# A change to a kernel

A Trainium2 kernel in raw Bass for eight cores. Each change is traced through the code before it is run; then its result is given, and at the end why.

## The inputs

From the reference program:

~~~python
kernel_name = 'mk_seq_postln_d1_jaxref_2048_bd54ba'
def setup_inputs(seed: int = 0):
    np.random.seed(seed)
    _w = jnp.asarray
    def _L0_attn_setup():
        import jax, jax.numpy as jnp
        import numpy as np
        B, T, D = (4, 2048, 2048)
        HS, NH, NG = (128, 16, 4)
        R = NH // NG
        key = jax.random.key(seed)
        ks = jax.random.split(key, 8)
        s = 0.02
        return {'x': jax.random.normal(ks[0], (B, T, D), dtype=jnp.float32), 'WQ': jax.random.normal(ks[1], (HS * NH, D), dtype=jnp.float32) * s, 'bQ': jax.random.normal(ks[2], (HS * NH,), dtype=jnp.float32) * s, 'WK': jax.random.normal(ks[3], (HS * NG, D), dtype=jnp.float32) * s, 'bK': jax.random.normal(ks[4], (HS * NG,), dtype=jnp.float32) * s, 'WV': jax.random.normal(ks[5], (HS * NG, D), dtype=jnp.float32) * s, 'bV': jax.random.normal(ks[6], (HS * NG,), dtype=jnp.float32) * s, 'proj': jax.random.normal(ks[7], (HS * NH, D), dtype=jnp.float32) * s}
    _L0_attn_in = _L0_attn_setup()
    def _L0_ffn_setup():
        import jax, jax.numpy as jnp
        import numpy as np
        HIDDEN = 2048
        INTER = 5632
        B, S = (2, 2048)
        def _ternary(key, shape):
            return jax.random.randint(key, shape, -1, 2).astype(jnp.float32)
        key = jax.random.key(seed)
        ks = jax.random.split(key, 7)
        x = jax.random.normal(ks[0], (B, S, HIDDEN), dtype=jnp.float32)
        gate_w = _ternary(ks[1], (INTER, HIDDEN))
        up_w = _ternary(ks[2], (INTER, HIDDEN))
        down_w = _ternary(ks[3], (HIDDEN, INTER))
        gate_s = jax.random.uniform(ks[4], (INTER,), minval=0.01, maxval=0.1, dtype=jnp.float32)
        up_s = jax.random.uniform(ks[5], (INTER,), minval=0.01, maxval=0.1, dtype=jnp.float32)
        down_s = jax.random.uniform(ks[6], (HIDDEN,), minval=0.01, maxval=0.1, dtype=jnp.float32)
        return {'x': x, 'gate_w': gate_w, 'up_w': up_w, 'down_w': down_w, 'gate_s': gate_s, 'up_s': up_s, 'down_s': down_s}
    _L0_ffn_in = _L0_ffn_setup()
    _d = {
        "L0_attn_x": _L0_attn_in["x"],
        "L0_attn_WQ": _L0_attn_in["WQ"],
        "L0_attn_bQ": _L0_attn_in["bQ"],
        "L0_attn_WK": _L0_attn_in["WK"],
        "L0_attn_bK": _L0_attn_in["bK"],
        "L0_attn_WV": _L0_attn_in["WV"],
        "L0_attn_bV": _L0_attn_in["bV"],
        "L0_attn_proj": _L0_attn_in["proj"],
        "L0_ffn_gate_w": _L0_ffn_in["gate_w"],
        "L0_ffn_up_w": _L0_ffn_in["up_w"],
        "L0_ffn_down_w": _L0_ffn_in["down_w"],
        "L0_ffn_gate_s": _L0_ffn_in["gate_s"],
        "L0_ffn_up_s": _L0_ffn_in["up_s"],
        "L0_ffn_down_s": _L0_ffn_in["down_s"],
    }
    _x0 = _d["L0_attn_x"]
    _d["L0_attn_x"] = jax.random.normal(jax.random.fold_in(jax.random.key(seed), 1), (2, 4096, 2048), dtype=_x0.dtype)
    del _x0
    return _d
~~~

## The kernel

This version passes the check below. Parts that the changes do not touch are left out, as marked.

~~~python
import math
import numpy as np
import ml_dtypes
import concourse.bass as bass
import concourse.mybir as mybir
from concourse.bass_utils import run_bass_kernel_spmd
F32 = mybir.dt.float32
BF16 = mybir.dt.bfloat16
AF = mybir.ActivationFunctionType
OP = mybir.AluOpType
AX = mybir.AxisListType
D = 2048
CT = 16
DQ = 512
T = 4096
NQ = 1024
NT = 8
IT = 44
HI = 6
EPS = 1e-5
RSQ = math.sqrt(128.0)
NEG = -1.0e30
BASE = 16512
KB = 1024
class Prog:
# ... lines 26 to 31 left out
    def sem(self, name):
        if name not in self.sems:
            self.sems[name] = self.nc.alloc_semaphore(name)
            self.cnt[name] = 0
        return name
    def op(self, eng, fn, waits=(), inc=True):
        name = self.sem(self.own[eng]) if inc else None
        self.q[eng].append((fn, [w for w in waits if w is not None], name, 1))
        if not inc:
            return None
        self.cnt[name] += 1
        return (name, self.cnt[name])
    def pe(self, fn, waits=(), inc=False):
        return self.op("tensor", fn, waits, inc)
    def ve(self, fn, waits=(), inc=True):
        return self.op("vector", fn, waits, inc)
    def se(self, fn, waits=(), inc=True):
        return self.op("scalar", fn, waits, inc)
    def dma(self, eng, fn, sem, waits=()):
        name = self.sem(sem)
        self.q[eng].append((fn, [w for w in waits if w is not None], name, 16))
        self.cnt[name] += 16
        return (name, self.cnt[name])
    def wait(self, eng, waits):
        self.q[eng].append((None, [w for w in waits if w is not None], None, 0))
    def emit(self):
        with self.nc.Block() as blk:
            for eng, items in self.q.items():
                def body(e, items=items):
                    seen = {}
                    for fn, waits, name, k in items:
                        for s, v in waits:
                            if seen.get(s, 0) < v:
                                e.wait_ge(self.sems[s], v)
                                seen[s] = v
                        if fn is not None:
                            ins = fn(e)
                            if name is not None:
                                ins.then_inc(self.sems[name], k)
                start = {"sync": blk.sync, "gpsimd": blk.gpsimd, "scalar": blk.scalar,
                                 "tensor": blk.tensor, "vector": blk.vector}[eng]
                start(body)
def build_program():
    nc = bass.Bass("TRN2", target_bir_lowering=False)
    def din(name, shape, dt=F32):
        return nc.dram_tensor(name, shape, dt, kind="ExternalInput").ap()
    xT = din("xT", [NT, 128, CT, 512])
    xq = din("xq", [NT, 128, D])
    wkd = din("wkd", [128, CT, DQ])
    wknd = din("wknd", [128, 4, D])
    wvd = din("wvd", [128, CT, DQ])
    wqd = din("wqd", [CT, 128, 4, DQ])
    prd = din("prd", [4, 4, 128, 4, 512])
    gud = din("gud", [IT, 128, 2, CT, 128])
    dnd = din("dnd", [4, 11, 128, 4, 512])
    bkd = din("bkd", [128, 4])
    bqd = din("bqd", [128, 4, 4])
    bqr = din("bqr", [4, DQ])
    bvr = din("bvr", [1, DQ])
    gsd = din("gsd", [128, IT])
    usd = din("usd", [128, IT])
    dsd = din("dsd", [1, D])
    mskd = din("mskd", [128, 512], BF16)
    idbd = din("idbd", [128, 128], BF16)
    outd = nc.dram_tensor("outd", [NQ, D], F32, kind="ExternalOutput").ap()
    x1fd = nc.dram_tensor("x1fd", [NQ, D], F32, kind="Internal").ap()
    out_r = outd.rearrange("(q p) o -> q p o", p=128)
    x1f_r = x1fd.rearrange("(q p) o -> q p o", p=128)
    x1f_c = x1fd.rearrange("(q p) o -> p q o", p=128)
    def sb(name, shape, dt, kb):
        return nc.alloc_sbuf_tensor_at(name, [128] + shape, dt, offset=BASE + int(kb * KB))
    kT = [sb("kT%d" % j, [4, 512], BF16, 80 + 8 * j) for j in range(HI)]
    vv = [sb("vv%d" % j, [4, 512], BF16, kb) for j, kb in enumerate((84, 92, 100, 108, 116, 124, 16, 20))]
    wkn = sb("wkn", [4, D], BF16, 0)
    qw = sb("qw", [CT, 256], BF16, 24)
    wk = sb("wk", [CT, DQ], BF16, 0)
    wv = sb("wv", [CT, DQ], BF16, 64)
    wqs = sb("wqs", [CT, DQ], BF16, 152)
    xown = sb("xown", [CT, 512], BF16, 16)
    xown4 = [sb("xown4", [CT, 128], BF16, 192), sb("xown5", [CT, 128], BF16, 196)]
    xch = [sb("xch%d" % i, [CT, 512], BF16, kb) for i, kb in enumerate((32, 48, 128))]
    XB = [0, 1, 2, 1, 0, 1, 0, 1]
    stg = [sb("stg%d" % i, [4, 512], F32, 168 + 8 * i) for i in range(3)]
    pjs = sb("pjs", [4, D], BF16, 128)
    qT = sb("qT", [4, NQ], BF16, 144)
    qn = sb("qn", [DQ], BF16, 205)
    LSC = sb("lsc", [4, 512], F32, 24)
    LPP = [sb("lpp0", [4, 512], BF16, 184), sb("lpp1", [3, 512], BF16, 188)]
    LZN = sb("lzn", [512], BF16, 191)
    USC = sb("usc_", [8, 512], F32, 152)
    UPP = sb("upp", [8, 512], BF16, 184)
    UZN = sb("uzn", [512], BF16, 78)
    x1b = sb("x1b", [D], BF16, 74)
    y1 = [sb("y1%d" % i, [D], F32, kb) for i, kb in enumerate((168, 176, 152, 160))]
    pt = [sb("pt%d" % i, [4, 128], BF16, 192 + i) for i in range(4)]
    zT = [sb("zT%d" % i, [4, 128], BF16, 196 + i) for i in range(4)]
    x1T = [sb("x1T0", [CT, 512], BF16, 0), sb("x1T1", [CT, 512], BF16, 16)]
    gu = [sb("gu%d" % i, [2, CT, 128], BF16, 32 + 8 * i) for i in range(4)]
    hT = [sb("hT0", [IT, 512], BF16, 64), sb("hT1", [IT, 512], BF16, 108)]
    dT = [sb("dT%d" % i, [4, 512], BF16, 152 + 4 * i) for i in range(8)]
    sil = [sb("sil%d" % i, [512], F32, 200 + 2 * i) for i in range(2)]
    y2 = sb("y2", [NT, D], F32, 0)
    x1r = sb("x1r", [NT, 512], F32, 184)
    x1n = sb("x1n", [128], F32, 205.5)
    dsb = [sb("dsb0", [512], F32, 200), sb("dsb1", [512], F32, 202)]
    bvb = sb("bvb", [DQ], F32, 200)
    bqb = sb("bqb", [DQ], F32, 202)
    msk = sb("msk", [512], BF16, 204)
    o = 206.0
    def small(name, shape, dt=F32, size=4):
        nonlocal o
        t = sb(name, shape, dt, o)
        o += -(-math.prod(shape) * size // 32) * 32 / KB
        return t
    gsc = small("gsc", [IT])
    usc = small("usc", [IT])
    bkc = small("bkc", [4])
    bkh = small("bkh", [4, 2], BF16, 2)
    qb = small("qb", [2])
    bqc = small("bqc", [4])
    bq16 = small("bq16", [4, 4])
    idb = small("idb", [128], BF16, 2)
    mx = small("mx", [2, 8])
    nmx = small("nmx", [NT])
# ... lines 156 to 158 left out
    mv = small("mv", [2, 2])
    ve_ = small("vpe", [2])
    lnv = small("lnv", [2])
    rstd = small("rstd", [2])
    st2 = sb("st2", [NT, 5, 6], F32, 204)
    mv2 = sb("mv2", [NT, 2], F32, 205)
    lv2 = sb("lv2", [NT, 3], F32, 205.25)
    assert o <= 207.8
    bank = [nc.alloc_psum_tensor("pb%d" % i, [128, 512], F32) for i in range(8)]
    bankb = [b[:].bitcast(BF16) for b in bank]
    P = Prog(nc)
    bf = [None] * 8
    t_wk, t_wv = [None] * CT, [None] * CT
    t_x = [[None] * CT for _ in range(NT)]
    def load_piece(dst, src, lo, hi, sem, table, waits=()):
        tk = P.dma("gpsimd", lambda e: e.dma_start(out=dst[:, lo:hi, :], in_=src[:, lo:hi, :]),
                   sem, waits)
        for ct in range(lo, hi):
            table[ct] = tk
    def load_x(j, waits):
        for p in range(4):
            load_piece(xch[XB[j]], xT[j], 4 * p, 4 * p + 4, "x%d_%d" % (XB[j], p), t_x[j],
                       waits if p == 0 else ())
    cuts0 = [0, 2, 4, 8, 12, 14, 16]
    for p, (lo, hi) in enumerate(zip(cuts0, cuts0[1:])):
        load_piece(wk, wkd, lo, hi, "wk%d" % p, t_wk)
        load_piece(xch[0], xT[0], lo, hi, "xa%d" % p, t_x[0])
    load_x(1, [t_wk[8]])
    for p in range(4):
        load_piece(wv, wvd, 4 * p, 4 * p + 4, "wv%d" % p, t_wv, [t_x[0][15]])
    load_x(2, [t_wv[7]])
    t_c = {}
    def const(nm, dst, src, waits=()):
        t_c[nm] = P.dma("sync", lambda e: e.dma_start(out=dst, in_=src), "c_" + nm, waits)
    const("bkc", bkc[:], bkd)
    const("bvb", bvb[:], bvr.broadcast_to([128, DQ]), [t_x[0][4]])
    const("bqr", stg[0][:], bqr.unsqueeze(0).broadcast_to([128, 4, DQ]), [t_x[1][15]])
    for nm, dst, src in (("bq16", bq16[:], bqd), ("idb", idb[:], idbd), ("msk", msk[:], mskd),
                         ("gsc", gsc[:], gsd), ("usc", usc[:], usd)):
        const(nm, dst, src)
    t_bqc = None
    t_stg = [None, None, None]
    t_wq, t_pj = [None] * CT, [None] * 16
    fold_q = []
    def stage(src, table, i, dst, b, gate=None):
        tl = P.dma("sync", lambda e: e.dma_start(out=stg[b][:], in_=src), "stg%d" % b,
                   [t_stg[b], gate])
        fold_q.append((b, tl, table, i, dst))
    def fold():
        b, tl, table, i, dst = fold_q.pop(0)
        t1 = P.ve(lambda e: e.tensor_add(stg[b][:, 0:2, :], stg[b][:, 0:2, :], stg[b][:, 2:4, :]),
                  [tl])
        t_stg[b] = table[i] = P.ve(
            lambda e: e.tensor_add(dst, stg[b][:, 0, :], stg[b][:, 1, :]), [t1])
        return b
    n_wq = n_pj = 0
    def stage_wq(b, gate=None):
        nonlocal n_wq
        i = n_wq
        n_wq += 1
        stage(wqd[i], t_wq, i, wqs[:, i, :], b, gate)
    def stage_pj(b):
        nonlocal n_pj
        i = n_pj
        n_pj += 1
        g, c = i % 4, i // 4
        stage(prd[g, c], t_pj, i, pjs[:, g, c * 512:(c + 1) * 512], b)
    def folds_wq(n):
        for _ in range(n):
            b = fold()
            if n_wq < CT:
                stage_wq(b)
            else:
                stage_pj(b)
    def folds_pj(n):
        for _ in range(n):
            b = fold()
            if n_pj < 16 and b < 2:
                stage_pj(b)
    t_kT = [[None] * 4 for _ in range(NT)]
    t_vv = [None] * 32
    t_own = [None] * 6
    t_qT = [None] * NT
    t_kv = [None] * NT
    def evac_k(j, dq, bk, tm):
        t_kT[j][dq] = bf[bk] = P.se(lambda e: e.activation(
            out=kT[j][:, dq, :], in_=bank[bk][:], func=AF.Identity,
            bias=bkc[:, dq:dq + 1]), [tm, t_c["bkc"]])
    def evac_v(j, sv, bk, tm):
        t_vv[j * 4 + sv] = bf[bk] = P.ve(lambda e: e.tensor_add(
            vv[j][:, sv, :], bank[bk][:], bvb[:]), [tm, t_c["bvb"]])
    def mm_k(j, dq, ct, bk, waits, inc):
        return P.pe(lambda e: e.matmul(
            bank[bk][:], wk[:, ct, dq * 128:(dq + 1) * 128], xch[XB[j]][:, ct, :],
            start=(ct == 0), stop=(ct == CT - 1)), waits, inc)
    def mm_v(j, sv, ct, bk, waits, inc):
        return P.pe(lambda e: e.matmul(
            bank[bk][:], xch[XB[j]][:, ct, sv * 128:(sv + 1) * 128], wv[:, ct, :],
            start=(ct == 0), stop=(ct == CT - 1)), waits, inc)
    def k_group(j, dq, bk):
        for ct in range(CT):
            tm = mm_k(j, dq, ct, bk, [t_x[j][ct], bf[bk] if ct == 0 else None], ct == CT - 1)
        evac_k(j, dq, bk, tm)
    def v_group(j, sv, bk):
        for ct in range(CT):
            tm = mm_v(j, sv, ct, bk, [t_wv[ct], t_x[j][ct], bf[bk] if ct == 0 else None], ct == CT - 1)
        evac_v(j, sv, bk, tm)
        t_kv[j] = tm
    def own_copy(j):
        dst = xown[:, :, j * 128:(j + 1) * 128] if j < 4 else xown4[j - 4][:]
        t_own[j] = P.ve(lambda e: e.tensor_copy(dst, xch[XB[j]][:, :, 0:128]),
                        [t_x[j][ct] for ct in range(CT)])
    def k_outer(j, cuts, b0):
        for lo, hi in zip(cuts, cuts[1:]):
            for dq in range(4):
                for ct in range(lo, hi):
                    tm = mm_k(j, dq, ct, b0 + dq, [t_wk[ct], t_x[j][ct]], ct == CT - 1)
                if hi == CT:
                    evac_k(j, dq, b0 + dq, tm)
    def v_outer(j, b0):
        for lo in range(0, CT, 4):
            for sv in range(4):
                for ct in range(lo, lo + 4):
                    tm = mm_v(j, sv, ct, b0 + sv, [t_wv[ct], bf[b0 + sv] if ct == 0 else None],
                              ct == CT - 1)
                if lo + 4 == CT:
                    evac_v(j, sv, b0 + sv, tm)
        t_kv[j] = tm
        own_copy(j)
    def q_batch():
        for ct in range(CT):
            for dq in range(4):
                tm = P.pe(lambda e, ct=ct, dq=dq: e.matmul(
                    bank[dq][:], wqs[:, ct, dq * 128:(dq + 1) * 128], xown[:, ct, :],
                    start=(ct == 0), stop=(ct == CT - 1)),
                    [t_wq[ct], t_own[3], bf[dq]] if ct == 0 else [t_wq[ct]], ct == CT - 1)
                if ct == CT - 1:
                    t_qT[0] = bf[dq] = P.se(lambda e, dq=dq: e.activation(
                        out=qT[:, dq, 0:512], in_=bank[dq][:], func=AF.Identity,
                        bias=bqc[:, dq:dq + 1]), [tm, t_bqc])
        for i in range(1, 4):
            t_qT[i] = t_qT[0]
    t_qn = [None] * NT
    t_qn_free = None
    t_bqb = None
    def q_tile(i, bk):
        src = xown4[i - 4][:] if i < 6 else xch[XB[i]][:, :, 0:128]
        for ct in range(CT):
            tm = P.pe(lambda e, ct=ct: e.matmul(
                bank[bk][:], src[:, ct, :], wqs[:, ct, :],
                start=(ct == 0), stop=(ct == CT - 1)),
                [bf[bk], t_wq[CT - 1], t_own[5]] if ct == 0 else (), ct == CT - 1)
        if i > 5:
            t_kv[i] = tm
        t_qn[i] = bf[bk] = P.ve(lambda e: e.tensor_add(qn[:], bank[bk][:], bqb[:]),
                                [tm, t_bqb, t_qn_free])
    def q_turn(i, bk):
        nonlocal t_qn_free
        for dq in range(4):
            tm = P.pe(lambda e, dq=dq: e.transpose(
                bankb[bk][:, dq * 128:(dq + 1) * 128], qn[:, dq * 128:(dq + 1) * 128],
                idb[:]), [bf[bk], t_qn[i], t_c["idb"]] if dq == 0 else (), dq == 3)
        t_qn_free = tm
        t_qT[i] = bf[bk] = P.se(lambda e: e.activation(
            out=qT[:, :, i * 128:(i + 1) * 128],
            in_=bankb[bk][:, 0:512].rearrange("p (d t) -> p d t", d=4), func=AF.Copy), [tm])
    k_outer(0, cuts0, 0)
    k_outer(1, [0, 4, 8, 12, 16], 4)
    v_outer(0, 0)
    stage_wq(1, t_wv[15])
    stage_wq(2)
    t_wkn = None
    for j in range(1, HI):
        if 1 < j < 5:
            u = (None, None, 1, 0, 3)[j]
            load_x(j + 1, [t_kv[u], t_own[u]])
        if j > 1:
            for dq in range(4):
                k_group(j, dq, dq)
        tk = t_kT[j][3]
        if j == 1:
            v_outer(1, 4)
        else:
            for sv in range(4):
                v_group(j, sv, 4 + sv)
            own_copy(j)
        if j == 1:
            t = P.ve(lambda e: e.tensor_add(stg[0][:, 0:2, :], stg[0][:, 0:2, :], stg[0][:, 2:4, :]),
                     [t_c["bqr"]])
            t_bqc = P.ve(lambda e: e.tensor_reduce(bqc[:], bq16[:], axis=AX.X, op=OP.add),
                         [t_c["bq16"]])
            t_bqb = t_stg[0] = P.ve(
                lambda e: e.tensor_add(bqb[:], stg[0][:, 0, :], stg[0][:, 1, :]), [t])
            stage_wq(0)
        if j < 5:
            folds_wq([0, 3, 4, 4, 5][j])
        if j == 5:
            load_x(6, [t_kv[4], t_own[4], t_wq[14]])
            load_x(7, [t_kv[5], t_own[5]])
            t_wkn = [P.dma("gpsimd", lambda e, h=h: e.dma_start(
                out=wkn[:, 2 * h:2 * h + 2, :], in_=wknd[:, 2 * h:2 * h + 2, :]), "wkn%d" % h, [tk])
                for h in range(2)]
            q_batch()
            q_tile(5, 5)
    order = [3, 2, 1, 0, 7, 6, 5, 4]
    place = {i: m for m, i in enumerate(order)}
    S_BANKS, T_BANKS, Z_BANK = [2, 3], [4, 5, 7], 6
    ns = nt = npt = 0
    t_sc = {}
    t_pp = {}
    t_zn_free = None
# ... lines 370 to 375 left out
    t_qw = t_qb = None
    t1 = P.ve(lambda e: e.tensor_copy(bkh[:, :, 0], bkc[:]), [t_c["bkc"]])
    t_bkh = P.ve(lambda e: e.tensor_sub(bkh[:, :, 1], bkc[:], bkh[:, :, 0]), [t1])
    t_qw2 = []
    def query_keys():
        nonlocal t_qw, t_qb
        for i in (6, 7):
            for g in range(4):
                tm = P.pe(lambda e, i=i, g=g: e.matmul(
                    bank[6][:, 2 * (i - HI):2 * (i - HI) + 2], qT[:, g, i * 128:(i + 1) * 128],
                    bkh[:, g, :], start=(g == 0), stop=(g == 3)),
                    [bf[6], t_bkh, t_qT[6], t_qT[7]] if i == 6 and g == 0 else (), i == 7 and g == 3)
        t_qb = bf[6] = P.ve(lambda e: e.tensor_reduce(
            qb[:], bank[6][:, 0:4].rearrange("p (i h) -> p i h", i=2), axis=AX.X, op=OP.add), [tm])
        for h in range(8):
            bk = (0, 1, 7)[h % 3]
            for d in (2 * h, 2 * h + 1):
                for g in range(4):
                    tm = P.pe(lambda e, d=d, g=g, bk=bk: e.matmul(
                        bank[bk][:, (d % 2) * 256:(d % 2 + 1) * 256],
                        wkn[:, g, d * 128:(d + 1) * 128], qT[:, g, HI * 128:NQ],
                        start=(g == 0), stop=(g == 3)),
                        [bf[bk], *t_wkn, t_qT[6], t_qT[7]] if d % 2 == 0 and g == 0 else (),
                        d % 2 == 1 and g == 3)
            dst = qw[:, 2 * h:2 * h + 2, :].rearrange("p d t -> p (d t)")
            if h % 2 == 0:
                t_a = bf[bk] = P.se(lambda e, dst=dst, bk=bk: e.activation(
                    out=dst, in_=bank[bk][:], func=AF.Copy), [tm, t_sc["l"]])
            else:
                t_b = bf[bk] = P.ve(lambda e, dst=dst, bk=bk: e.tensor_copy(dst, bank[bk][:]),
                                    [tm, t_sc["l"]])
        t_qw = t_a
        t_qw2.append(t_b)
# ... lines 409 to 420 left out
    def sc_of(i):
        return (USC, "u") if i > 3 else (LSC, "l")
    def pp_of(i):
        return (UPP, "u") if i > 3 else (LPP[(3 - i) % 2], (3 - i) % 2)
    buf1 = [0, 1, 0, 1, 0, 1, 2, 3]
    def load_xq(m):
        i, b = order[m], buf1[m]
        w = [t_st1[order[m - 2]], t_x1b[order[m - 2]]] if 2 <= m < 6 else ([t_stg[b]] if m < 2 else [t_exp[4][-1]])
        t_xq[i] = P.dma("sync", lambda e: e.dma_start(out=y1[b][:], in_=xq[i]), "xq%d" % b,
                        [t for t in w if t is not None])
    def scores(i):
        nonlocal ns
        b = place[i] % 2
        buf, key = sc_of(i)
        for c in [c for c in range(i, -1, -1) if c < HI] + [c for c in range(i, -1, -1) if c >= HI]:
            bk = S_BANKS[ns % 2]
            ns += 1
            if c < HI:
                for dq in range(4):
                    tm = P.pe(lambda e, c=c, dq=dq, bk=bk: e.matmul(
                        bank[bk][:], qT[:, dq, i * 128:(i + 1) * 128], kT[c][:, dq, :],
                        start=(dq == 0), stop=(dq == 3 and c < i)),
                        [bf[bk], t_qT[i], t_kT[c][3]] if dq == 0 else (), dq == 3 and c < i)
            else:
                for ct in range(CT):
                    tm = P.pe(lambda e, c=c, ct=ct, bk=bk: e.matmul(
                        bank[bk][:], qw[:, ct, (i - HI) * 128:(i - HI + 1) * 128], xch[XB[c]][:, ct, :],
                        start=(ct == 0), stop=(ct == CT - 1 and c < i)),
                        [bf[bk], t_qw, *t_qw2, t_x[c][15]] if ct == 0 else (), ct == CT - 1 and c < i)
            if c == i:
                tm = P.pe(lambda e, bk=bk: e.matmul(
                    bank[bk][:], idb[:], msk[:], start=False, stop=True), [t_c["msk"], t_c["idb"]], True)
            tv = bf[bk] = P.ve(lambda e, c=c, bk=bk: e.tensor_scalar(
                out=buf[:, i - c, :], in0=bank[bk][:],
                scalar1=qb[:, i - HI:i - HI + 1] if c >= HI else 0.0, scalar2=None,
                op0=OP.add, op1=OP.max, accum_out=mx[:, b, c:c + 1]),
                [tm, t_sc.get(key), t_qb if c >= HI else None])
        tn = P.ve(lambda e: e.tensor_reduce(
            nmx[:, i:i + 1], mx[:, b, 0:i + 1], axis=AX.X, op=OP.max, negate=True), [tv])
        t_nm[i] = tn
        t_last_sc[i] = tm
    def softmax(i):
        buf, key = sc_of(i)
        pb, pkey = pp_of(i)
        tn = t_nm[i]
        n = i + 1
        cuts = [(0, (n + 1) // 2, 0), ((n + 1) // 2, n, 1)] if n > 2 else [(0, n, 0)]
        te = []
        for lo, hi, h in cuts:
            te.append(P.se(lambda e, lo=lo, hi=hi, h=h: e.activation(
                out=pb[:, lo:hi, :], in_=buf[:, lo:hi, :], func=AF.Exp,
                bias=nmx[:, i:i + 1], scale=1.0, accum_out=sm[:, i, h:h + 1]), [tn, t_pp.get(pkey)]))
        t_sc[key] = te[-1]
        t_exp[i] = [te[0] if p < cuts[0][1] else te[-1] for p in range(n)]
# ... lines 475 to 477 left out
        bk = T_BANKS[nt % len(T_BANKS)]
# ... lines 479 to 491 left out
    def turn_ahead(i):
        turned[i] = [turn_p(i, c) for c in range(i, max(i - 3, -1), -1)]
    def values(i, hooks=None):
        hooks = hooks or {}
        cs = list(range(i, -1, -1))
        ready = dict(enumerate(turned.get(i, [])))
        for m in range(len(cs) + 2):
            if m < len(cs) and m not in ready:
                ready[m] = turn_p(i, cs[m])
            if m >= 2:
                c = cs[m - 2]
                r, tv = ready[m - 2]
                for j in range(4):
                    first, last = m == 2 and j == 0, m == len(cs) + 1 and j == 3
                    tm = P.pe(lambda e, c=c, r=r, j=j, first=first, last=last: e.matmul(
                        bank[Z_BANK][:], pt[r][:, j, :], vv[c][:, j, :],
                        start=first, stop=last),
                        [tv, t_vv[c * 4 + 3], bf[Z_BANK] if first else None] if j == 0 else (), j == 3)
                t_pt[r] = tm
            if m in hooks:
                hooks[m]()
        t_z[i] = tm
        zn = UZN if i > 3 else LZN
        t_zn[i] = bf[Z_BANK] = P.ve(lambda e: e.tensor_copy(zn[:], bank[Z_BANK][:]),
                                    [tm, t_zn_free])
    def turn_z(i):
        nonlocal nt, t_zn_free
        zn = UZN if i > 3 else LZN
        bk = T_BANKS[nt % len(T_BANKS)]
        nt += 1
        for d in range(4):
            tm = P.pe(lambda e, d=d: e.transpose(
                bankb[bk][:, d * 128:(d + 1) * 128], zn[:, d * 128:(d + 1) * 128], idb[:]),
                [bf[bk], t_zn[i]] if d == 0 else (), d == 3)
        t_zn_free = tm
        t_zTr[i] = bf[bk] = P.ve(lambda e: e.tensor_copy(
            zT[i % 4][:].rearrange("p d t -> p (d t)"), bankb[bk][:, 0:512]), [tm, t_zT[i % 4]])
# ... lines 529 to 538 left out
    def project(i, c, pb):
        b, h = buf1[place[i]], place[i] % 2
        if c == 0:
            reciprocal(i)
        for d in range(4):
            tm = P.pe(lambda e, d=d: e.matmul(
                bank[pb][:], zT[i % 4][:, d, :], pjs[:, d, c * 512:(c + 1) * 512],
                start=(d == 0), stop=(d == 3)),
                [bf[pb], t_zTr[i], t_pj[4 * c + 3]] if d == 0 else (), d == 3)
        ty = bf[pb] = P.ve(lambda e: e.scalar_tensor_tensor(
            out=y1[b][:, c * 512:(c + 1) * 512], in0=bank[pb][:], scalar=rec[:, i:i + 1],
            in1=y1[b][:, c * 512:(c + 1) * 512], op0=OP.mult, op1=OP.add),
            [tm, t_rec[i], t_xq[i]])
        t_zT[i % 4] = tm
        t_y[i][c] = ty
# ... lines 554 to 566 left out
        t1 = P.se(lambda e: e.activation(out=lnv[:, h:h + 1], in_=ve_[:, h:h + 1], func=AF.Ln), [t_stat[i]])
        t1 = P.se(lambda e: e.activation(out=rstd[:, h:h + 1], in_=lnv[:, h:h + 1], func=AF.Exp,
                                         scale=-0.5), [t1])
# ... lines 570 to 611 left out
    def half(it, tch, w, bk, more=()):
        s, tg = gu_at[it]
        xw = [t for i in range(4 * tch, 4 * tch + 4) for t in t_x1T[i]]
        for ct in range(CT):
            tm = P.pe(lambda e, ct=ct: e.matmul(
                bank[bk][:], gu[s][:, w, ct, :], x1T[tch][:, ct, :],
                start=(ct == 0), stop=(ct == CT - 1)),
                [tg, bf[bk]] + xw if ct == 0 else (), ct == CT - 1)
        t_gu_free[s] = tm
        return tm
    def unit(it, tch, gb, ub, more=(), between=()):
        nonlocal nu
        s = nu % 2
        nu += 1
        tm = half(it, tch, 0, gb)
        ta = bf[gb] = P.se(lambda e: e.activation(
            out=sil[s][:], in_=bank[gb][:], func=AF.Silu, scale=gsc[:, it:it + 1]),
            [tm, t_sil[s], t_c["gsc"], *more])
        for fn in between:
            fn()
        tm = half(it, tch, 1, ub)
        t_h[it][tch] = bf[ub] = t_sil[s] = P.ve(lambda e: e.scalar_tensor_tensor(
            out=hT[tch][:, it, :], in0=bank[ub][:], scalar=usc[:, it:it + 1],
            in1=sil[s][:], op0=OP.mult, op1=OP.mult), [tm, ta, t_c["usc"], *more])
    folds_pj(1)
    v_group(6, 0, 0)
    q_turn(5, 5)
    scores(3)
    softmax(3)
    folds_pj(1)
    q_tile(4, 1)
    folds_pj(1)
    turn_ahead(3)
    v_group(6, 1, 0)
    folds_pj(1)
    values(3)
    scores(2)
    softmax(2)
    folds_pj(1)
    q_turn(4, 5)
    v_group(6, 2, 1)
    folds_pj(1)
    turn_z(3)
    turn_ahead(2)
    v_group(6, 3, 0)
    folds_pj(1)
    values(2)
    scores(1)
    softmax(1)
    folds_pj(1)
    q_tile(6, 1)
    folds_pj(1)
    turn_z(2)
    turn_ahead(1)
    v_group(7, 0, 0)
    folds_pj(1)
    q_turn(6, 5)
    values(1)
    q_tile(7, 1)
    folds_pj(1)
    scores(0)
    softmax(0)
    folds_pj(1)
    turn_z(1)
    v_group(7, 1, 0)
    folds_pj(1)
    q_turn(7, 5)
    turn_ahead(0)
    v_group(7, 2, 1)
    folds_pj(1)
    values(0)
    v_group(7, 3, 0)
    turn_z(0)
    query_keys()
    folds_pj(2)
    load_xq(0)
    load_xq(1)
    FIRST = 6
    u_more = [t_vv[31], t_qn[7]]
    def part(i, c, pb):
        return lambda: project(i, c, pb)
    prev = None
    for i, lo in ((7, 3), (6, 2), (5, 1), (4, 0)):
        scores(i)
        if i == 6:
            for it in range(4):
                load_gu(it, [t_last_sc[6]] if it == 0 else ())
        if prev is not None:
            turn_x1(lo + 1)
        softmax(i)
        if prev is not None:
            turn_z(prev)
        project(lo, 0, 0)
# ... lines 705 to 764 left out
    t_x1r = None
    t_out = []
    gate_end = [t_h[IT - 1][0], t_h[IT - 1][1]]
    def down(ch):
# ... lines 769 to 772 left out
        t_x1r = P.dma("sync", lambda e, ch=ch: e.dma_start(
            out=x1r[:], in_=x1f_c[:, :, ch * 512:(ch + 1) * 512]), "x1r",
            [t_st1[i] for i in range(NT)] + (gate_end if ch == 0 else [t_add[NT - 1]]))
        def mm(tt, it, waits, inc, lo=0, hi=512, bk=None):
            s = ch * 11 + it // 4
            return P.pe(lambda e: e.matmul(
                bank[tt if bk is None else bk][:, 0:hi - lo], hT[tt // 4][:, it, (tt % 4) * 128:(tt % 4 + 1) * 128], dT[s % 8][:, it % 4, lo:hi],
                start=(it == (cut if lo else 0)), stop=(it == IT - 1)), waits, inc)
        cut = 40 if ch < 3 else 16
        tm = None
        for it in range(cut):
            s = ch * 11 + it // 4
            for tt in range(NT):
                hw = t_h[IT - 5] if it == 0 else (t_h[IT - 1] if it == IT - 4 else [])
                tm = mm(tt, it, [t_dT[s], bf[tt] if it == 0 else None, *hw], it % 4 == 3 and tt == NT - 1)
            if it % 4 == 3:
                t_dT_free[s] = tm
                if s + 8 < 44:
                    load_dT(s + 8, [tm])
        t_st = [None] * NT
        for tt in range(NT):
            narrow = ch == 3 and tt == NT - 1
            for lo, hi, bk in [(0, 384, tt), (384, 512, 0)] if narrow else [(0, 512, tt)]:
                for it in range(cut, IT):
                    s = ch * 11 + it // 4
                    hw = t_h[IT - 1] if it == IT - 4 else []
                    ws = [t_dT[s], *hw] if it % 4 == 0 else []
                    tm = mm(tt, it, ws + [bf[0]] if lo and it == cut else ws, it == IT - 1, lo, hi, bk)
                c0, c1 = ch * 512 + lo, ch * 512 + hi
                e0, e1 = (0, 512) if narrow and not lo else (lo, hi)
                dst = x1n if lo else y2[:, tt, :]
                t_st[tt] = P.ve(lambda e, tt=tt, lo=lo, hi=hi, bk=bk, dst=dst, e0=e0, e1=e1: e.scalar_tensor_tensor(
                    out=dst[:, 0:128] if lo else dst[:, ch * 512 + e0:ch * 512 + e1],
                    in0=bank[bk][:, e0 - lo:e1 - lo], scalar=1.0,
                    in1=dsb[ch % 2][:, e0:e1], op0=OP.mult, op1=OP.mult),
                    [tm, t_ds[ch], *(gate_end if ch == 0 else ())])
                if ch == 3:
                    ta = P.ve(lambda e, tt=tt, lo=lo, e0=e0, e1=e1, dst=dst: e.tensor_add(
                        y2[:, tt, ch * 512 + e0:ch * 512 + e1], y2[:, tt, ch * 512 + e0:ch * 512 + e1],
                        dst[:, 0:128] if lo else x1r[:, tt, e0:e1]), [t_st[tt], t_x1r])
                    tb = P.ve(lambda e, tt=tt, lo=lo, c0=c0, c1=c1: e.bn_stats(
                        out=st2[:, tt, 4 if lo else ch, :], in_=y2[:, tt, c0:c1]), [ta])
            bf[tt] = t_st[tt]
            if ch == 3:
                t1 = P.ve(lambda e, tt=tt, n=5 if narrow else 4: e.bn_aggr(
                    out=mv2[:, tt, :], in_=st2[:, tt, 0:n, :].rearrange("p a s -> p (a s)")), [tb])
                t1 = P.ve(lambda e, tt=tt: e.tensor_scalar(
                    out=lv2[:, tt, 0:1], in0=mv2[:, tt, 1:2], scalar1=float(EPS), scalar2=None,
                    op0=OP.add), [t1])
                t1 = P.se(lambda e, tt=tt: e.activation(
                    out=lv2[:, tt, 1:2], in_=lv2[:, tt, 0:1], func=AF.Ln), [t1])
                t1 = P.se(lambda e, tt=tt: e.activation(
                    out=lv2[:, tt, 2:3], in_=lv2[:, tt, 1:2], func=AF.Exp, scale=-0.5), [t1])
                if tt < NT - 1:
                    pieces = [(0, D, "vector")]
                else:
                    pieces = [(1280, 1664, "scalar"), (0, 640, "vector"), (1664, D, "scalar"),
                              (640, 1280, "vector")]
                    tb = P.ve(lambda e, tt=tt: e.tensor_scalar(
                        out=lv2[:, tt, 0:1], in0=mv2[:, tt, 0:1], scalar1=lv2[:, tt, 2:3],
                        scalar2=-1.0, op0=OP.mult, op1=OP.mult), [t1])
                for c0, c1, eng in pieces:
                    if eng == "vector":
                        tn = P.ve(lambda e, tt=tt, c0=c0, c1=c1: e.tensor_scalar(
                            out=y2[:, tt, c0:c1], in0=y2[:, tt, c0:c1],
                            scalar1=mv2[:, tt, 0:1], scalar2=lv2[:, tt, 2:3],
                            op0=OP.subtract, op1=OP.mult), [t1])
                    else:
                        tn = P.se(lambda e, tt=tt, c0=c0, c1=c1: e.activation(
                            out=y2[:, tt, c0:c1], in_=y2[:, tt, c0:c1], func=AF.Identity,
                            scale=lv2[:, tt, 2:3], bias=lv2[:, tt, 0:1]), [tb])
                    t_out.append(P.dma("sync" if eng == "vector" else "scalar",
                                       lambda e, tt=tt, c0=c0, c1=c1: e.dma_start(
                                           out=out_r[tt][:, c0:c1], in_=y2[:, tt, c0:c1]),
                                       "out" if eng == "vector" else "outs", [tn]))
        s0 = ch * 11 + cut // 4
        for s in range(s0, ch * 11 + 11):
            t_dT_free[s] = tm
            if s + 8 < 44:
                load_dT(s + 8, [tm])
        if ch < 3:
            for tt in range(NT):
                t_add[tt] = P.ve(lambda e, tt=tt: e.tensor_add(
                    y2[:, tt, ch * 512:(ch + 1) * 512], y2[:, tt, ch * 512:(ch + 1) * 512],
                    x1r[:, tt, :]), [t_st[tt], t_x1r])
                P.ve(lambda e, tt=tt: e.bn_stats(
                    out=st2[:, tt, ch, :], in_=y2[:, tt, ch * 512:(ch + 1) * 512]), [t_add[tt]])
    for ch in range(4):
        down(ch)
    P.wait("sync", [t_out[-1], t_out[-2]])
    P.emit()
    return nc
def rows(c):
    b, cc = c // 4, c % 4
    return b, (np.arange(NT)[:, None] * 512 + cc * 128 + np.arange(128)[None, :]).reshape(-1)
def kernel(L0_attn_x, L0_attn_WQ, L0_attn_bQ, L0_attn_WK, L0_attn_bK,
           L0_attn_WV, L0_attn_bV, L0_attn_proj, L0_ffn_gate_w, L0_ffn_up_w,
           L0_ffn_down_w, L0_ffn_gate_s, L0_ffn_up_s, L0_ffn_down_s):
    f32 = np.float32
    def arr(a):
        return np.asarray(a, f32)
    def con(a):
        return np.ascontiguousarray(a)
    x = arr(L0_attn_x)
    WQ, WK, WV, proj = arr(L0_attn_WQ), arr(L0_attn_WK), arr(L0_attn_WV), arr(L0_attn_proj)
    wkd = con(WK.reshape(DQ, CT, 128).transpose(2, 1, 0))
    wvd = con(WV.reshape(DQ, CT, 128).transpose(2, 1, 0))
    wknd = con(WK.reshape(4, 128, D).transpose(1, 0, 2))
    wqd = con(WQ.reshape(4, DQ, CT, 128).transpose(2, 3, 0, 1))
    prd = con(proj.reshape(4, 4, 128, 4, 512).transpose(1, 3, 2, 0, 4))
    g4 = arr(L0_ffn_gate_w).reshape(IT, 128, CT, 128).transpose(0, 3, 2, 1)
    u4 = arr(L0_ffn_up_w).reshape(IT, 128, CT, 128).transpose(0, 3, 2, 1)
    gud = con(np.stack([g4, u4], axis=2))
    dnd = con(arr(L0_ffn_down_w).reshape(4, 512, 11, 4, 128).transpose(0, 2, 4, 3, 1))
    bQ = arr(L0_attn_bQ)
    shared = dict(
        wkd=wkd, wknd=wknd, wvd=wvd, wqd=wqd, prd=prd, gud=gud, dnd=dnd,
        bkd=con(arr(L0_attn_bK).reshape(4, 128).T),
        bqd=con(bQ.reshape(4, 4, 128).transpose(2, 1, 0)),
        bqr=con(bQ.reshape(4, DQ)),
        bvr=con(arr(L0_attn_bV).reshape(1, DQ)),
        gsd=con(arr(L0_ffn_gate_s).reshape(IT, 128).T),
        usd=con(arr(L0_ffn_up_s).reshape(IT, 128).T),
        dsd=con(arr(L0_ffn_down_s).reshape(1, D)),
        idbd=np.eye(128, dtype=f32).astype(ml_dtypes.bfloat16))
    in_maps = []
    for c in range(8):
        b, own = rows(c)
        cc = c % 4
        tiles = [cc] + [t for t in range(4) if t != cc]
        xb = x[b].reshape(NT, 4, 128, D)[:, tiles].reshape(NT, 512, CT, 128)
        xTc = con(xb.transpose(0, 3, 2, 1))
        s = np.concatenate([t * 128 + np.arange(128) for t in tiles])
        t = cc * 128 + np.arange(128)
        m = np.where(s[None, :] > t[:, None], f32(NEG), f32(0.0)).astype(ml_dtypes.bfloat16)
        in_maps.append(dict(shared, xT=xTc, xq=con(x[b][own].reshape(NT, 128, D)), mskd=con(m)))
    nc = build_program()
    res = run_bass_kernel_spmd(nc, in_maps, core_ids=list(range(8)))
# ... lines 911 to 916 left out
~~~

## The check

Each version is built for the chip and then run in the instruction-level simulator with its race detector on. The run must end, and the outputs must be finite and agree with the reference within bounds. A version can fail by a data race, a semaphore race, a deadlock, NaN or inf, wrong values, a read of memory that it has not written, or a refusal by the build. The simulator fills memory that was never written with NaN and refuses most reads of bytes that still belong to an earlier tile. The race detector takes semaphore waits and drains, with what follows from them, as order. Queue order serves between TensorE's matmuls and transposes, except in the row-tile case below; on another engine it does not order a compute instruction's write after an earlier compute instruction's read, whatever the distance. It also counts as data races, when nothing orders them, two engines on one PSUM bank and 32-partition quadrant, reads included; two matmuls from different row tiles of one tiling mode into one bank and quadrant; and two Pool instructions in which different Q7 cores both read or both write the same 16 partitions, the cores being counted from each operand's start partition. A wait on an engine's compute instruction covers its earlier compute instructions. Most reads of SBUF or PSUM bytes last written under another tensor's name are refused, padding included.

## Change 1, to the kernel above

~~~diff
--- before.py
+++ after.py
@@ -86,7 +86,6 @@
     dnd = din("dnd", [4, 11, 128, 4, 512])
     bkd = din("bkd", [128, 4])
     bqd = din("bqd", [128, 4, 4])
-    bqr = din("bqr", [4, DQ])
     bvr = din("bvr", [1, DQ])
     gsd = din("gsd", [128, IT])
     usd = din("usd", [128, IT])
@@ -111,10 +110,9 @@
     xown4 = [sb("xown4", [CT, 128], BF16, 192), sb("xown5", [CT, 128], BF16, 196)]
     xch = [sb("xch%d" % i, [CT, 512], BF16, kb) for i, kb in enumerate((32, 48, 128))]
     XB = [0, 1, 2, 1, 0, 1, 0, 1]
-    stg = [sb("stg%d" % i, [4, 512], F32, 168 + 8 * i) for i in range(3)]
+    stg = [sb("stg%d" % i, [4, 512], F32, kb) for i, kb in enumerate((168, 176, 184, 112, 120, 0, 8))]
     pjs = sb("pjs", [4, D], BF16, 128)
     qT = sb("qT", [4, NQ], BF16, 144)
-    qn = sb("qn", [DQ], BF16, 205)
     LSC = sb("lsc", [4, 512], F32, 24)
     LPP = [sb("lpp0", [4, 512], BF16, 184), sb("lpp1", [3, 512], BF16, 188)]
     LZN = sb("lzn", [512], BF16, 191)
@@ -132,10 +130,9 @@
     sil = [sb("sil%d" % i, [512], F32, 200 + 2 * i) for i in range(2)]
     y2 = sb("y2", [NT, D], F32, 0)
     x1r = sb("x1r", [NT, 512], F32, 184)
-    x1n = sb("x1n", [128], F32, 205.5)
+    x1n = sb("x1n", [192], F32, 205.25)
     dsb = [sb("dsb0", [512], F32, 200), sb("dsb1", [512], F32, 202)]
     bvb = sb("bvb", [DQ], F32, 200)
-    bqb = sb("bqb", [DQ], F32, 202)
     msk = sb("msk", [512], BF16, 204)
     o = 206.0
     def small(name, shape, dt=F32, size=4):
@@ -162,7 +159,7 @@
     rstd = small("rstd", [2])
     st2 = sb("st2", [NT, 5, 6], F32, 204)
     mv2 = sb("mv2", [NT, 2], F32, 205)
-    lv2 = sb("lv2", [NT, 3], F32, 205.25)
+    lv2 = sb("lv2", [NT, 3], F32, 205.0625)
     assert o <= 207.8
     bank = [nc.alloc_psum_tensor("pb%d" % i, [128, 512], F32) for i in range(8)]
     bankb = [b[:].bitcast(BF16) for b in bank]
@@ -179,7 +176,7 @@
         for p in range(4):
             load_piece(xch[XB[j]], xT[j], 4 * p, 4 * p + 4, "x%d_%d" % (XB[j], p), t_x[j],
                        waits if p == 0 else ())
-    cuts0 = [0, 2, 4, 8, 12, 14, 16]
+    cuts0 = [0, 4, 8, 12, 14, 16]
     for p, (lo, hi) in enumerate(zip(cuts0, cuts0[1:])):
         load_piece(wk, wkd, lo, hi, "wk%d" % p, t_wk)
         load_piece(xch[0], xT[0], lo, hi, "xa%d" % p, t_x[0])
@@ -192,49 +189,36 @@
         t_c[nm] = P.dma("sync", lambda e: e.dma_start(out=dst, in_=src), "c_" + nm, waits)
     const("bkc", bkc[:], bkd)
     const("bvb", bvb[:], bvr.broadcast_to([128, DQ]), [t_x[0][4]])
-    const("bqr", stg[0][:], bqr.unsqueeze(0).broadcast_to([128, 4, DQ]), [t_x[1][15]])
-    for nm, dst, src in (("bq16", bq16[:], bqd), ("idb", idb[:], idbd), ("msk", msk[:], mskd),
+    const("bq16", bq16[:], bqd, [t_x[1][15]])
+    for nm, dst, src in (("idb", idb[:], idbd), ("msk", msk[:], mskd),
                          ("gsc", gsc[:], gsd), ("usc", usc[:], usd)):
         const(nm, dst, src)
     t_bqc = None
-    t_stg = [None, None, None]
+    t_stg = [None] * 7
     t_wq, t_pj = [None] * CT, [None] * 16
-    fold_q = []
-    def stage(src, table, i, dst, b, gate=None):
+    todo = [(wqd[i], t_wq, i, wqs[:, i, :]) for i in range(CT)]
+    todo += [(prd[i % 4, i // 4], t_pj, i, pjs[:, i % 4, (i // 4) * 512:(i // 4 + 1) * 512])
+             for i in range(16)]
+    staged = []
+    use = [True, True, True, True, True, False, False]
+    def stage(b, gate=None):
+        if not todo or not use[b]:
+            return
+        src, table, i, dst = todo.pop(0)
         tl = P.dma("sync", lambda e: e.dma_start(out=stg[b][:], in_=src), "stg%d" % b,
                    [t_stg[b], gate])
-        fold_q.append((b, tl, table, i, dst))
-    def fold():
-        b, tl, table, i, dst = fold_q.pop(0)
-        t1 = P.ve(lambda e: e.tensor_add(stg[b][:, 0:2, :], stg[b][:, 0:2, :], stg[b][:, 2:4, :]),
-                  [tl])
-        t_stg[b] = table[i] = P.ve(
-            lambda e: e.tensor_add(dst, stg[b][:, 0, :], stg[b][:, 1, :]), [t1])
-        return b
-    n_wq = n_pj = 0
-    def stage_wq(b, gate=None):
-        nonlocal n_wq
-        i = n_wq
-        n_wq += 1
-        stage(wqd[i], t_wq, i, wqs[:, i, :], b, gate)
-    def stage_pj(b):
-        nonlocal n_pj
-        i = n_pj
-        n_pj += 1
-        g, c = i % 4, i // 4
-        stage(prd[g, c], t_pj, i, pjs[:, g, c * 512:(c + 1) * 512], b)
-    def folds_wq(n):
+        staged.append((b, tl, table, i, dst))
+    def folds(n):
         for _ in range(n):
-            b = fold()
-            if n_wq < CT:
-                stage_wq(b)
-            else:
-                stage_pj(b)
-    def folds_pj(n):
-        for _ in range(n):
-            b = fold()
-            if n_pj < 16 and b < 2:
-                stage_pj(b)
+            b, tl, table, i, dst = staged.pop(0)
+            t1 = P.ve(lambda e: e.tensor_add(stg[b][:, 0:2, :], stg[b][:, 0:2, :],
+                                             stg[b][:, 2:4, :]), [tl])
+            t_stg[b] = table[i] = P.ve(
+                lambda e: e.tensor_add(dst, stg[b][:, 0, :], stg[b][:, 1, :]), [t1])
+            stage(b)
+    def retire(*bufs):
+        for b in bufs:
+            use[b] = False
     t_kT = [[None] * 4 for _ in range(NT)]
     t_vv = [None] * 32
     t_own = [None] * 6
@@ -243,7 +227,8 @@
     def evac_k(j, dq, bk, tm):
         t_kT[j][dq] = bf[bk] = P.se(lambda e: e.activation(
             out=kT[j][:, dq, :], in_=bank[bk][:], func=AF.Identity,
-            bias=bkc[:, dq:dq + 1]), [tm, t_c["bkc"]])
+            bias=bkc[:, dq:dq + 1]), [tm, t_c["bkc"], t_stg[3] if j == 4 else None,
+                                      t_stg[4] if j == 5 else None])
     def evac_v(j, sv, bk, tm):
         t_vv[j * 4 + sv] = bf[bk] = P.ve(lambda e: e.tensor_add(
             vv[j][:, sv, :], bank[bk][:], bvb[:]), [tm, t_c["bvb"]])
@@ -298,35 +283,27 @@
                         bias=bqc[:, dq:dq + 1]), [tm, t_bqc])
         for i in range(1, 4):
             t_qT[i] = t_qT[0]
-    t_qn = [None] * NT
-    t_qn_free = None
-    t_bqb = None
     def q_tile(i, bk):
         src = xown4[i - 4][:] if i < 6 else xch[XB[i]][:, :, 0:128]
-        for ct in range(CT):
-            tm = P.pe(lambda e, ct=ct: e.matmul(
-                bank[bk][:], src[:, ct, :], wqs[:, ct, :],
-                start=(ct == 0), stop=(ct == CT - 1)),
-                [bf[bk], t_wq[CT - 1], t_own[5]] if ct == 0 else (), ct == CT - 1)
+        for dq in range(4):
+            for ct in range(CT):
+                tm = P.pe(lambda e, ct=ct, dq=dq: e.matmul(
+                    bank[bk][:, dq * 128:(dq + 1) * 128], wqs[:, ct, dq * 128:(dq + 1) * 128],
+                    src[:, ct, :], start=(ct == 0), stop=(ct == CT - 1)),
+                    [bf[bk], t_wq[CT - 1], t_own[5]] if ct == 0 and dq == 0 else (),
+                    ct == CT - 1 and dq == 3)
         if i > 5:
             t_kv[i] = tm
-        t_qn[i] = bf[bk] = P.ve(lambda e: e.tensor_add(qn[:], bank[bk][:], bqb[:]),
-                                [tm, t_bqb, t_qn_free])
-    def q_turn(i, bk):
-        nonlocal t_qn_free
         for dq in range(4):
-            tm = P.pe(lambda e, dq=dq: e.transpose(
-                bankb[bk][:, dq * 128:(dq + 1) * 128], qn[:, dq * 128:(dq + 1) * 128],
-                idb[:]), [bf[bk], t_qn[i], t_c["idb"]] if dq == 0 else (), dq == 3)
-        t_qn_free = tm
-        t_qT[i] = bf[bk] = P.se(lambda e: e.activation(
-            out=qT[:, :, i * 128:(i + 1) * 128],
-            in_=bankb[bk][:, 0:512].rearrange("p (d t) -> p d t", d=4), func=AF.Copy), [tm])
+            t_qT[i] = bf[bk] = P.se(lambda e, dq=dq: e.activation(
+                out=qT[:, dq, i * 128:(i + 1) * 128], in_=bank[bk][:, dq * 128:(dq + 1) * 128],
+                func=AF.Identity, bias=bqc[:, dq:dq + 1]), [tm, t_bqc])
     k_outer(0, cuts0, 0)
     k_outer(1, [0, 4, 8, 12, 16], 4)
     v_outer(0, 0)
-    stage_wq(1, t_wv[15])
-    stage_wq(2)
+    for b in range(5):
+        stage(b, t_wv[15])
+    t_bqc = P.ve(lambda e: e.tensor_reduce(bqc[:], bq16[:], axis=AX.X, op=OP.add), [t_c["bq16"]])
     t_wkn = None
     for j in range(1, HI):
         if 1 < j < 5:
@@ -336,30 +313,30 @@
             for dq in range(4):
                 k_group(j, dq, dq)
         tk = t_kT[j][3]
+        if j == 3:
+            retire(3)
+        if j == 4:
+            retire(4)
+        if j == 5:
+            retire(2)
+            use[5] = use[6] = True
+            stage(5, tk)
+            stage(6, tk)
         if j == 1:
             v_outer(1, 4)
+            folds(4)
         else:
             for sv in range(4):
                 v_group(j, sv, 4 + sv)
+                if j < 5 or sv < 3:
+                    folds(1)
             own_copy(j)
-        if j == 1:
-            t = P.ve(lambda e: e.tensor_add(stg[0][:, 0:2, :], stg[0][:, 0:2, :], stg[0][:, 2:4, :]),
-                     [t_c["bqr"]])
-            t_bqc = P.ve(lambda e: e.tensor_reduce(bqc[:], bq16[:], axis=AX.X, op=OP.add),
-                         [t_c["bq16"]])
-            t_bqb = t_stg[0] = P.ve(
-                lambda e: e.tensor_add(bqb[:], stg[0][:, 0, :], stg[0][:, 1, :]), [t])
-            stage_wq(0)
-        if j < 5:
-            folds_wq([0, 3, 4, 4, 5][j])
         if j == 5:
             load_x(6, [t_kv[4], t_own[4], t_wq[14]])
             load_x(7, [t_kv[5], t_own[5]])
-            t_wkn = [P.dma("gpsimd", lambda e, h=h: e.dma_start(
-                out=wkn[:, 2 * h:2 * h + 2, :], in_=wknd[:, 2 * h:2 * h + 2, :]), "wkn%d" % h, [tk])
-                for h in range(2)]
             q_batch()
             q_tile(5, 5)
+            folds(1)
     order = [3, 2, 1, 0, 7, 6, 5, 4]
     place = {i: m for m, i in enumerate(order)}
     S_BANKS, T_BANKS, Z_BANK = [2, 3], [4, 5, 7], 6
@@ -633,61 +610,58 @@
         t_h[it][tch] = bf[ub] = t_sil[s] = P.ve(lambda e: e.scalar_tensor_tensor(
             out=hT[tch][:, it, :], in0=bank[ub][:], scalar=usc[:, it:it + 1],
             in1=sil[s][:], op0=OP.mult, op1=OP.mult), [tm, ta, t_c["usc"], *more])
-    folds_pj(1)
     v_group(6, 0, 0)
-    q_turn(5, 5)
     scores(3)
     softmax(3)
-    folds_pj(1)
+    folds(1)
     q_tile(4, 1)
-    folds_pj(1)
+    folds(1)
     turn_ahead(3)
     v_group(6, 1, 0)
-    folds_pj(1)
+    folds(1)
     values(3)
     scores(2)
     softmax(2)
-    folds_pj(1)
-    q_turn(4, 5)
+    folds(1)
     v_group(6, 2, 1)
-    folds_pj(1)
+    folds(1)
     turn_z(3)
     turn_ahead(2)
     v_group(6, 3, 0)
-    folds_pj(1)
+    folds(1)
+    retire(5, 6)
     values(2)
     scores(1)
     softmax(1)
-    folds_pj(1)
+    folds(1)
     q_tile(6, 1)
-    folds_pj(1)
+    folds(1)
     turn_z(2)
     turn_ahead(1)
     v_group(7, 0, 0)
-    folds_pj(1)
-    q_turn(6, 5)
+    folds(1)
     values(1)
     q_tile(7, 1)
-    folds_pj(1)
     scores(0)
     softmax(0)
-    folds_pj(1)
+    folds(1)
     turn_z(1)
     v_group(7, 1, 0)
-    folds_pj(1)
-    q_turn(7, 5)
+    folds(1)
     turn_ahead(0)
+    t_wkn = [P.dma("gpsimd", lambda e, h=h: e.dma_start(
+        out=wkn[:, 2 * h:2 * h + 2, :], in_=wknd[:, 2 * h:2 * h + 2, :]), "wkn%d" % h,
+        [t_stg[5], t_stg[6]]) for h in range(2)]
     v_group(7, 2, 1)
-    folds_pj(1)
+    folds(len(staged))
     values(0)
     v_group(7, 3, 0)
     turn_z(0)
     query_keys()
-    folds_pj(2)
     load_xq(0)
     load_xq(1)
     FIRST = 6
-    u_more = [t_vv[31], t_qn[7]]
+    u_more = [t_vv[31]]
     def part(i, c, pb):
         return lambda: project(i, c, pb)
     prev = None
@@ -792,7 +766,7 @@
         t_st = [None] * NT
         for tt in range(NT):
             narrow = ch == 3 and tt == NT - 1
-            for lo, hi, bk in [(0, 384, tt), (384, 512, 0)] if narrow else [(0, 512, tt)]:
+            for lo, hi, bk in [(0, 320, tt), (320, 512, 0)] if narrow else [(0, 512, tt)]:
                 for it in range(cut, IT):
                     s = ch * 11 + it // 4
                     hw = t_h[IT - 1] if it == IT - 4 else []
@@ -802,14 +776,14 @@
                 e0, e1 = (0, 512) if narrow and not lo else (lo, hi)
                 dst = x1n if lo else y2[:, tt, :]
                 t_st[tt] = P.ve(lambda e, tt=tt, lo=lo, hi=hi, bk=bk, dst=dst, e0=e0, e1=e1: e.scalar_tensor_tensor(
-                    out=dst[:, 0:128] if lo else dst[:, ch * 512 + e0:ch * 512 + e1],
+                    out=dst[:, 0:192] if lo else dst[:, ch * 512 + e0:ch * 512 + e1],
                     in0=bank[bk][:, e0 - lo:e1 - lo], scalar=1.0,
                     in1=dsb[ch % 2][:, e0:e1], op0=OP.mult, op1=OP.mult),
                     [tm, t_ds[ch], *(gate_end if ch == 0 else ())])
                 if ch == 3:
                     ta = P.ve(lambda e, tt=tt, lo=lo, e0=e0, e1=e1, dst=dst: e.tensor_add(
                         y2[:, tt, ch * 512 + e0:ch * 512 + e1], y2[:, tt, ch * 512 + e0:ch * 512 + e1],
-                        dst[:, 0:128] if lo else x1r[:, tt, e0:e1]), [t_st[tt], t_x1r])
+                        dst[:, 0:192] if lo else x1r[:, tt, e0:e1]), [t_st[tt], t_x1r])
                     tb = P.ve(lambda e, tt=tt, lo=lo, c0=c0, c1=c1: e.bn_stats(
                         out=st2[:, tt, 4 if lo else ch, :], in_=y2[:, tt, c0:c1]), [ta])
             bf[tt] = t_st[tt]
@@ -823,14 +797,14 @@
                     out=lv2[:, tt, 1:2], in_=lv2[:, tt, 0:1], func=AF.Ln), [t1])
                 t1 = P.se(lambda e, tt=tt: e.activation(
                     out=lv2[:, tt, 2:3], in_=lv2[:, tt, 1:2], func=AF.Exp, scale=-0.5), [t1])
-                if tt < NT - 1:
+                if tt < NT - 2:
                     pieces = [(0, D, "vector")]
                 else:
-                    pieces = [(1280, 1664, "scalar"), (0, 640, "vector"), (1664, D, "scalar"),
-                              (640, 1280, "vector")]
                     tb = P.ve(lambda e, tt=tt: e.tensor_scalar(
                         out=lv2[:, tt, 0:1], in0=mv2[:, tt, 0:1], scalar1=lv2[:, tt, 2:3],
                         scalar2=-1.0, op0=OP.mult, op1=OP.mult), [t1])
+                    pieces = [(0, D, "scalar")] if tt == NT - 2 else [
+                        (1472, D, "scalar"), (0, 736, "vector"), (736, 1472, "vector")]
                 for c0, c1, eng in pieces:
                     if eng == "vector":
                         tn = P.ve(lambda e, tt=tt, c0=c0, c1=c1: e.tensor_scalar(
@@ -859,7 +833,7 @@
                     out=st2[:, tt, ch, :], in_=y2[:, tt, ch * 512:(ch + 1) * 512]), [t_add[tt]])
     for ch in range(4):
         down(ch)
-    P.wait("sync", [t_out[-1], t_out[-2]])
+    P.wait("sync", [t_out[-1], t_out[-3]])
     P.emit()
     return nc
 def rows(c):
@@ -889,7 +863,6 @@
         wkd=wkd, wknd=wknd, wvd=wvd, wqd=wqd, prd=prd, gud=gud, dnd=dnd,
         bkd=con(arr(L0_attn_bK).reshape(4, 128).T),
         bqd=con(bQ.reshape(4, 4, 128).transpose(2, 1, 0)),
-        bqr=con(bQ.reshape(4, DQ)),
         bvr=con(arr(L0_attn_bV).reshape(1, DQ)),
         gsd=con(arr(L0_ffn_gate_s).reshape(IT, 128).T),
         usd=con(arr(L0_ffn_up_s).reshape(IT, 128).T),
~~~

### Trace

1. The hunks, in diff order.
   - Input `bqr` is dropped.
   - `stg` grows from 3 to 7 buffers of 8 KiB at 168, 176, 184, 112, 120, 0 and 8. `qn` and `bqb` are removed.
   - `x1n` grows to 192 floats at 205.25, and `lv2` moves to 205.0625.
   - `cuts0` loses its 2, and const `bq16` takes the wait `t_x[1][15]`.
   - `stage`, `fold`, `folds_wq` and `folds_pj` become `todo`, `staged`, `stage(b, gate)`, `folds(n)` and `retire`.
   - `evac_k` gains waits on `t_stg[3]` (j=4) and `t_stg[4]` (j=5).
   - `q_tile` now writes q transposed into one bank in four quarters. `q_turn` is gone.
   - The j loop calls `folds(4)` at j=1, then one fold per v group. `retire` and stages 5 and 6 are added.
   - The fold schedule changes, the `wkn` DMAs move later, and `u_more` loses `t_qn[7]`.
   - The tail splits 320/192. Tile 6 is normalised on ScalarE, and the final wait uses `t_out[-3]`.

2. Overlays of the new buffers. `stg3` covers 112 to 120, which is kT4 and vv4. `stg4` covers kT5 and vv5. `stg5` and `stg6` cover wk at 0 to 16, later wkn.
   Items by hand: the start stages b0..b4 with items 0..4.
   - j=1 folds 0..3 and stages 5..8 in b0..b3.
   - j=2 folds items 4..7 and stages 9 (b4), 10, 11, 12.
   - j=3, after `retire(3)`, folds 8 (b3, not refilled), 9, 10, 11 and stages 13 (b4), 14, 15.
   - j=4, after `retire(4)`, folds 12..15 and stages 16 (b2), 17, 18.

   Is a buffer still in flight when kT4 is written? No: b3's last item is 8, its token is `t_stg[3]`, and `evac_k` waits for it. b4's last is 13, covered the same way at j=5.

3. j=5: `retire(2)`, then `stage(5, tk)` and `stage(6, tk)` load items 19 and 20. `tk` is the last K evacuation, which waited for the last matmul reading wk, so the overwrite is ordered. The folds then go 16, 17, 18, 19.
   In the later phase the remaining folds are 20 through 31. b5 ends with item 27 and b6 with item 28, both folded before the `wkn` DMA is traced, and that DMA waits `[t_stg[5], t_stg[6]]`. The last `folds(len(staged))` handles one entry, item 31. All 32 items are used.

4. `q_tile` layout. The stationary operand is `wqs[:, ct, dq*128:...]` and the moving one `src[:, ct, :]`, so the output is q dimension by token, as in `q_batch`. Each quarter's 16 matmuls finish before the next quarter's `start`. The Trainium skill's page "PSUM — Partial Sum Buffer" states that such a start clears the bits of the bank but not the data, so finished quarters stand. The evacuations wait for the matmul with dq=3, ct=15, and `bqc` is waited through `t_bqc`. Bank reuse waits `bf[bk]`. This closes.

5. Now the body of `folds`:
   `for _ in range(n):`
   `b, tl, table, i, dst = staged.pop(0)`
   `t1 = P.ve(lambda e: e.tensor_add(stg[b][:, 0:2, :], ...), [tl])`
   When does that lambda run? `op` only appends `fn` to `self.q[eng]`; the call is `ins = fn(e)` inside `emit`, after all tracing. The lambdas bind neither `b` nor `dst` as default arguments, so they read the local variables of that call of `folds` as the last trip left them. The removed `fold()` was a function called once per item, which gave each pair its own variables. Elsewhere the lambdas that a loop appends to the queue bind what the loop reassigns, for instance with `dq=dq` or `ct=ct`.
   For n=1 the last trip is the only trip, so every `folds(1)` is right. The one call with more trips is `folds(4)` at j=1.

6. `folds(4)` by hand. At trace time the entries are (b0, item 0), (b1, 1), (b2, 2), (b3, 3); waits and tokens are taken per trip, correctly. At emission all eight lambdas see b=3 and dst=`wqs[:, 3, :]`. The emitted VectorE stream is:
   - wait `stg0` ≥ 16, then add on `stg[3]`; wait t1, then `wqs[:, 3, :]` from `stg[3]`;
   - wait `stg1` ≥ 16, the same pair; wait `stg2` ≥ 16, the same pair;
   - wait `stg3` ≥ 16, the same pair.

   So `stg[3]` is read and rewritten by the first three pairs before VectorE waits for the DMA that fills it.

7. Does anything else order the item 3 DMA before the first pair? That DMA goes out on sync under semaphore `stg3` with gate `t_wv[15]`. The VectorE waits before it are `c_bq16`, PE tokens for `v_outer(0, 0)` and `v_outer(1, 4)`, `c_bvb` and load tokens. None follows from completion of the `stg3` transfer: PE waits only on x, wk and wv loads there, and the sync DMA increments only `stg3`. Completing the `stg0` transfer says nothing of `stg3`; the skill page "DMA: Bandwidth & Descriptors" states that two DMAs through the same engine are not ordered and that the full completion count is the order. Hence a DMA write of `stg3` and VectorE's read and write of the same 8 KiB are unordered. In time the transfer may well have landed, but no wait shows it.

8. Further damage: `wqs[:, 0:3, :]` is never written by anyone, since trips 0 to 2 all target index 3. `q_batch` reads `wqs[:, 0, ...]` at j=5, a read of unwritten bytes holding NaN. `wqs[:, 3, :]` is also summed repeatedly. These accesses come after the unordered pair of step 7 in program time.

9. Remaining places, briefly. `x1n`: 205.25 KiB plus 768 bytes ends at 206.0, exactly where `gsc` begins. `lv2`: 96 bytes from 205.0625 end near 205.157, and `mv2` ends at 205.0625. For tiles 6 and 7 the write of `lv2[.., 0:1]` waits on the Exp token, which covers Ln's read. `t_out[-3]` is the last `outs` DMA and `t_out[-1]` the last `out` DMA. These close.

10. Forecast: the fault is the late binding in `folds(4)`. Met first is VectorE working on `stg[3]` after waiting only for `stg0`, while the DMA into `stg[3]` is unordered with it; that holds on every schedule for the race detector. The read of unwritten `wqs` rows follows later at `q_batch`. A data race is expected.

Verdict before the run: it fails with a data race (chance of passing: 3 in 100).

### Result

The version failed with a data race.

~~~text
RaceCondition: Single-core race (core 0)
READ(stg3_71) without proper synchronization with prior op WRITE(stg3_71) that updates stg3 to 16, but this READ only waited on stg3 >= 0. The prior op is SDMA packets on HWDGE queue of SP (qSPDynamicHW) engines 0,1,2,3,4,5,6,7,8,9,10,11,12,13,14,15 (#10 on engine 0).
Prior Instruction I-158 :  SP DMACopy out=[dt.float32@stg3_71_set:[[2048, 128], [1, 2048]]] in=[dt.float32@wqd_set+786432:[[2048, 128], [1, 2048]]] queue=qSPDynamicHW mode=Copy oob_is_err=True cce_op=AluOpType.bypass single_packet=False ant_dge_precooked=True  update:S[stg3]+=16
Current Instruction I-7916 : DVE TensorTensor out=[dt.float32@stg3_71_set:[[2048, 128], [1, 1024]]] in=[dt.float32@stg3_71_set:[[2048, 128], [1, 1024]], dt.float32@stg3_71_set+1024:[[2048, 128], [1, 1024]]] op=AluOpType.add  update:S[ve]++1
~~~

## Trying a fix

Steps 5 and 6 found it. Prior `I-158` fills `stg3_71` from `wqd` offset 786432 = 3 × 128 × 4 × 512, item 3; current `I-7916` is a DVE add on that buffer with `stg3 >= 0`. Both lambdas in `folds` must bind each trip's `b` and `dst`.

~~~diff
--- before.py
+++ after.py
@@ -212,8 +212,8 @@
         for _ in range(n):
             b, tl, table, i, dst = staged.pop(0)
-            t1 = P.ve(lambda e: e.tensor_add(stg[b][:, 0:2, :], stg[b][:, 0:2, :],
+            t1 = P.ve(lambda e, b=b: e.tensor_add(stg[b][:, 0:2, :], stg[b][:, 0:2, :],
                                              stg[b][:, 2:4, :]), [tl])
             t_stg[b] = table[i] = P.ve(
-                lambda e: e.tensor_add(dst, stg[b][:, 0, :], stg[b][:, 1, :]), [t1])
+                lambda e, b=b, dst=dst: e.tensor_add(dst, stg[b][:, 0, :], stg[b][:, 1, :]), [t1])
             stage(b)
     def retire(*bufs):
~~~

Each emitted pair now works on the buffer whose `tl` it waited for, and items 0 to 3 fill `wqs[:, 0:4, :]`. No space or count changes. The first fault may have hidden another in the new overlays, the quarter-wise `q_tile` or the tail. Recounting gives 32 folds, `t_stg[3]` and `t_stg[4]` guarding `kT[4]` and `kT[5]`, and `wkn` waiting for items 27 and 28. The left-out lines carry the remaining risk. Chance of passing: 88 in 100.

The patched version passed the check.

The run confirms that binding `b=b` and `dst=dst` per trip cures the fault: each pair works on the buffer it waited for, and items 0 to 2 reach their `wqs` rows. It adds no wait and gives up no part of the change. No second call in the printed code needs mending. The new overlays, the quarter-wise `q_tile` and the tail passed only together, and the patched version was not run on a chip.

## Why change 1 failed

Python's closure rule decides the case: a lambda looks up an enclosing variable when it is called, and `op` leaves that call to `ins = fn(e)` in `emit`. Before the change, one call of `fold()` per item protected the two adds. A chip would be harmed too: by the code, `wqs[:, 0:3, :]` gets no fold at all, whatever the timing.

The trace in hindsight. The forecast was right, by the true cause. Steps 5 and 6 decided it.

Step 7 is false in "PE waits only on x, wk and wv loads there". `v_outer` also waits `bf[b0 + sv]`, the ScalarE tokens left by `evac_k`. Those waited on PE and `t_c["bkc"]`, not on `stg3` at j=1, so its conclusion stands.

The 32 items, b5 ending at 27 and b6 at 28, the one entry in the last `folds` and the byte sums of step 9 recount correctly.

The result settles that the race is reported first. Step 8's unwritten `wqs` rows were not run to; the patched version lacks that fault, since each item writes its own `dst`, and it passed with no further fault behind the first.

To carry over. When lambdas made in a loop run only later at emission, as here after a per-item helper was inlined into the loop, check that every variable that they read and a later trip reassigns is bound per trip, and look for a call with more than one trip.
